# A change to a kernel

A Trainium2 kernel in Tile. Each change is traced through the code before it is run; then its result is given, and at the end why.

## The inputs

From the reference program:

~~~python
kernel_name = 'mk_gnn_resnorm_d1_gnn_r8_608c05'
~~~

The reference program's inputs, by name, type and shape:

~~~text
x: float32 [6250, 256]
src: int32 [200000]
dst: int32 [200000]
L0_gnn_W_gc: float32 [256, 256]
L0_gnn_b_gc: float32 [256]
L0_gnn_W_res: float32 [256, 256]
L0_gnn_b_res: float32 [256]
L0_gnn_Wg: float32 [256, 64]
L0_gnn_bg: float32 [64]
L0_gnn_w1: float32 [64, 256, 512]
L0_gnn_b1: float32 [64, 512]
L0_gnn_w2: float32 [64, 512, 256]
L0_gnn_b2: float32 [64, 256]
L0_gnn_gamma: float32 [256]
L0_gnn_beta: float32 [256]
~~~

## The kernel

This version passes the check below. Parts that the changes do not touch are left out, as marked.

~~~python
from contextlib import ExitStack
import concourse.bass as bass
import concourse.tile as tile
from concourse import mybir
from concourse.bass import ds
from concourse.masks import make_identity
from concourse._compat import with_exitstack
F32 = mybir.dt.float32
F32R = mybir.dt.float32r
BF16 = mybir.dt.bfloat16
FP16 = mybir.dt.float16
I32 = mybir.dt.int32
# ... lines 13 to 16 left out
PSUM = bass.MemoryType.PSUM
# ... lines 18 to 20 left out
PE_E = mybir.EngineType.PE
# ... lines 22 to 24 left out
NT = N // TP
D = 256
H = 512
E = 64
CAP = 1024
BN_EPS = 1e-5
LN_EPS = 1e-5
NE = 200000
NGR = 1568
NGU = -(-NE // 128)
WIN = 128
ACW = N + WIN
PAD = 16384
FAR = float(1 << 20)
BIG = 1024.0
EXACT = 2048.0
MAGIC = 12582912.0
LEAD = 76.0
PAIRS = 8
MARGIN = 48
SIZES = ((2, 416), (5, 384), (7, 320), (12, 288), (22, 256), (31, 224), (40, 192), (46, 160), (64, 128))
FIRST = max(s for r, s in SIZES)
MOST = -(-FIRST // 128)
HAVE = [max(r for r, s in SIZES if s > 128 * k) for k in range(1, MOST)]
ENDS = [r + sum(min(r, h) for h in HAVE) for r in HAVE]
COLS = E + sum(HAVE)
FULL = CAP // 128
STEP = 16384.0
AHEAD = 4
EARLY = 4
OPENING, SECOND = 40, 80
def _place(r):
    return r + sum(min(r, h) for h in HAVE), 1 + sum(r < h for h in HAVE), next(s for a, s in SIZES if r < a)
SYNCED = mybir.DependencyInfo(mybir.DependencyClass.Sync, mybir.DependencyReason.DATA)
def _node(g):
    return N * min(1.0, g * 128 / NE) ** 2
def _plan():
    def density(g):
        return NE / (2.0 * (N * max(_node(g), 0.5)) ** 0.5)
    def spread(g, k):
        return _node(g + k) - _node(g) + (4.2 * (128.0 * k) ** 0.5 / density(g + k) if k else 0.0)
    def span(g, k):
        return 1.0 + spread(g, k)
    def fits(g, k, w, n):
        return span(g + (n - 1) * k, k) <= w and spread(g, (n - 1) * k) + 1.0 + w <= WIN
    def cost(k, w, n):
        return max(16.5 + n * k * (0.03 + w * 0.0208), 6.0 + n * (0.2 + w * 0.03), 9.5 + n * (0.17 + k * (0.15 + w * 0.014)))
    dense, g, pe = [], 0, 0.0
    while 16.0 + 1.03 * (pe + (NGU - g) * 0.265) < (NGU - g) * 1.77:
        best = None
        for w in range(2, 11):
            for k in range(1, 12):
                n = 1
                while fits(g, k, w, n + 1):
                    n += 1
                if not fits(g, k, w, n):
                    continue
                n = min(n, (OPENING if g == 0 else SECOND if g < 2 * SECOND else NGU) // k)
                if g == 0 and n * k < OPENING - 4:
                    continue
                c = (cost(k, w, n) if g else n * (0.17 + k * (0.15 + w * 0.014))) - 0.265 * n * k
                if best is None or c / (n * k) < best[0]:
                    best = (c / (n * k), k, w, n)
        _, k, w, n = best
        dense.append((g, k, w, n))
        g += n * k
        pe += cost(k, w, n)
    gather = []
    while g < NGU:
        k = 1
        while g + k < NGU and span(g, k + 1) <= WIN:
            k += 1
        gather.append((g, k))
        g += k
    return dense, gather, pe
DENSE, GATHER, DENSE_PE = _plan()
GD = GATHER[0][0]
ND = len(DENSE)
WMAX = max(c[2] for c in DENSE)
NPM = -(-max(c[3] for c in DENSE) // 8) * 8
# ... lines 105 to 110 stand in the diff
BELOW = [max(0, int(_node(c[0]) - MARGIN) // TP) for c in DENSE]
ABOVE = [NT] + [-(-int(_node(c[0]) + WIN + MARGIN) // TP) for c in GATHER[:-1]]
LOW = [b * TP for b in BELOW] + [0] * len(GATHER)
HIGH = [N] * ND + [a * TP - WIN for a in ABOVE[1:]] + [N]
@with_exitstack
def gnn_moe_kernel(ctx, tc, x_in, src, dst, bases, nexts, firsts, parts, lasts, runs, W_gc, b_gc, W_res, b_res, Wg, bg, w1, b1, w2, b2,
                   gamma, beta, out):
    nc = tc.nc
    V, S, G, T = nc.vector, nc.scalar, nc.gpsimd, nc.tensor
    def floor_div(o, v, by):
        V.tensor_scalar(o, v, 1.0 / by, 0.5 / by - 0.5, op0=ALU.mult, op1=ALU.add)
        V.tensor_scalar(o, o, MAGIC, MAGIC, op0=ALU.add, op1=ALU.subtract)
    def node_rows(ap, t0, n):
        return ap[t0 * TP:(t0 + n) * TP, :].rearrange("(t p) d -> p t d", p=TP)
    def node_dma(eng, to_sbuf, tile_ap, rows):
        for a, b in ((0, 112), (112, TP)):
            if to_sbuf:
                eng.dma_start(out=tile_ap[a:b], in_=rows[a:b])
            else:
                eng.dma_start(out=rows[a:b], in_=tile_ap[a:b])
    def bcast_rows(ap, n):
        return ap.rearrange("(o d) -> o d", o=1).to_broadcast([n, ap.shape[0]])
    def f32(ap):
        return ap.bitcast(F32)
    dram = ctx.enter_context(tc.tile_pool(name="dram", bufs=1, space=DRAM))
    h_dram = dram.tile([N + 1, 2 * D], F32, name="h_dram")
    z_dram = dram.tile([ACW, D + 2], F32, name="z_dram")
    r_dram = dram.tile([N, D], F32, name="r_dram")
    x_dram = dram.tile([N, D], F32, name="x_dram")
    mis_dram = dram.tile([128, NGR], F32, name="mis_dram")
    y_dram = dram.tile([2 * N + 128 * COLS, D], F32, name="y_dram")
    const = ctx.enter_context(tc.tile_pool(name="const", bufs=1))
    ident = const.tile([128, 128], F32, name="ident")
    make_identity(nc, ident)
    iota_f = const.tile([128, 128], F32, name="iota_f")
    G.iota(iota_f, pattern=[[1, 128]], base=0, channel_multiplier=0,
           allow_small_or_imprecise_dtypes=True)
    iota_h = const.tile([128, NT * WMAX], FP16, name="iota_h")
    for a in range(0, NT * WMAX, 128):
        b = min(a + 128, NT * WMAX)
        V.tensor_scalar(iota_h[:, a:b], iota_f[:, :b - a], float(a), None, op0=ALU.add)
    iota_2 = const.tile([128, 128, 2], BF16, name="iota_2")
    V.tensor_copy(iota_2, iota_f[:, :, None].to_broadcast([128, 128, 2]))
    pidx = const.tile([128, 1], F32, name="pidx")
    G.iota(pidx, pattern=[[0, 1]], base=0, channel_multiplier=1,
           allow_small_or_imprecise_dtypes=True)
    top = const.tile([TP, NT, 2], F32, name="top")
    topi = const.tile([TP, NT, 2], U32, name="topi")
    bsum = const.tile([TP, D], F32, name="bsum")
    wgate = const.tile([128, 2, E], F32, name="wgate")
    bgate = const.tile([TP, E], F32, name="bgate")
    with tc.tile_pool(name="edges", bufs=1) as ep, ExitStack() as later:
        srcg = ep.tile([128, NGR - GD], I32, name="srcg")
        nc.scalar.dma_start(out=srcg, in_=src[:, GD:])
        key = ep.tile([128, GD], F32, name="key")
        keyg = ep.tile([128, NGR - GD], FP16, name="keyg")
        lo_b = ep.tile([128, LG], BF16, name="lo_b")
        okc = ep.tile([128, ND], F32, name="okc")
        places = ep.tile([ND, NPM], I32, name="places")
        base_i = ep.tile([1, NC], I32, name="base_i")
        step_i = ep.tile([1, ND], I32, name="step_i")
        shift = ep.tile([128, NC + 1], F32, name="shift")
        okd = ep.tile([128, 1], F32, name="okd")
        s_out = ep.tile([TP, NT], F32, name="s_out")
        some = ep.tile([1, 1], I32, name="some")
        redo = ep.tile([1, 1], I32, name="redo")
        def pairs(t, c0, n, m):
            return t[:, c0:c0 + n].rearrange("p (c r) -> p c r", r=2)[:, :, None, :] \
                .to_broadcast([128, n // 2, m, 2])
        def hot_pairs(o, t, c0, n, m):
            V.tensor_tensor(o, pairs(t, c0, n, m),
                            iota_2[:, None, :m, :].to_broadcast([128, n // 2, m, 2]), ALU.is_equal)
        hrow = ep.tile([TP, NT, 2 * D], F32R, name="hrow")
        manual = later.enter_context(ExitStack())
        manual.enter_context(tc.manual_schedule())
        nmis = ep.tile([128, 3], F32, name="nmis")
        held_by = nmis[:, 2:3]
        off_place = ep.tile([1, 1], F32, name="off_place")
        with tc.tile_pool(name="late", bufs=1) as lp, tc.tile_pool(name="both", bufs=2) as bp, \
                tc.tile_pool(name="deg", bufs=1) as dp, tc.tile_pool(name="hot", bufs=2) as hp, \
                tc.tile_pool(name="ld", bufs=2) as ld, \
                tc.tile_pool(name="ps_deg", bufs=1, space=PSUM) as ps_deg, \
                tc.tile_pool(name="ps_a", bufs=2, space=PSUM) as ps_a:
# ... lines 194 to 211 left out
            part = dp.tile([128, 2, ND], F32, name="part")
            G.dma_start(out=part, in_=parts.rearrange("p (k c) -> p k c", k=2))
# ... lines 214 to 249 left out
            for k, values in enumerate((LOW, HIGH)):
                c = 0
                while c < NC:
                    m = 1
                    while c + m < NC and values[c + m] == values[c]:
# ... lines 255 to 288 left out
            def windows():
# ... lines 290 to 299 left out
                V.tensor_tensor(pos, part[:, 0, :], first[:, :ND], ALU.subtract)
                G.tensor_tensor(okc, okc, first[:, :ND], ALU.subtract)
                G.tensor_tensor(okc, okc, rows_w[:, 0, :], ALU.add)
                G.tensor_tensor(part[:, 1, :], part[:, 1, :], part[:, 0, :], ALU.subtract)
            def off_parts():
                V.tensor_tensor(away[:, 0, :], part[:, 1, :], rows_w[:, 0, :], ALU.is_gt)
                V.tensor_scalar(away[:, 1, :], part[:, 1, :], 0.0, None, op0=ALU.is_lt)
# ... lines 307 to 365 left out
                c0 = i * CG
                hot_row = hp.tile([128, CG // 2, 64, 2], BF16, name="hot_row")
                hot_pairs(hot_row, row_b, c0, CG, 64)
                hot_col = hp.tile([128, CG // 2, 2 * NT, 2], BF16, name="hot_col")
                hot_pairs(hot_col, col_b, c0, CG, 2 * NT)
                if i == 2:
                    split(HEAD, NGR)
                    G.tensor_tensor(following[:, :GD], following[:, :GD], base, ALU.subtract)
                    V.scalar_tensor_tensor(upmost, following[:, :GD], 0.0, wide, op0=ALU.add, op1=ALU.min)
                    for g, h, w in wides:
                        S.activation(wide[:, g:h], hi_b[:, g:h], AF.Copy, scale=0.5 * w)
                    G.dma_start(out=dstf, in_=dst)
                    windows()
                if i == 3:
                    nc.sync.dma_start(out=bsum, in_=bcast_rows(b_gc, TP))
                    nc.sync.dma_start(out=bres, in_=bcast_rows(b_res, TP))
                    nc.sync.dma_start(out=wgate, in_=Wg.rearrange("(k p) d -> p k d", p=128))
                    nc.sync.dma_start(out=bgate, in_=bcast_rows(bg, TP))
                if i == 8:
                    G.tensor_tensor(bsum, bsum, bres, ALU.add)
                if i in masks:
                    masks[i]()
                if i == 12:
                    placed()
                turned(i + 1)
                for c in range(CG):
                    r = c % 2
                    T.matmul(degp[64 * r:64 * r + 64, :], hot_row[:, c // 2, :, r],
                             hot_col[:, c // 2, :, r], start=(c0 + c < 2), stop=(c0 + c >= NGR - 2))
                if i < NGR // CG - 1:
                    project(i)
                if i < YR // 2:
                    zero_rows(2 * i, 2)
                if i == 48:
                    zero_rows(YR - 1, 1)
                    nc.sync.dma_start(out=y_dram[128 * YR:2 * N, :], in_=zeros[:2 * N - 128 * YR, :D])
                if i == 6:
                    for k in range(2):
                        nc.scalar.dma_start(out=h_dram[N:N + 1, k * D:(k + 1) * D], in_=zeros[0:1, :D])
                    nc.scalar.dma_start(out=z_dram[6272:ACW, :], in_=zeros[:ACW - 6272, :])
                if i % 6 == 0 and 6 <= i <= 42:
                    r = i // 6 * 7
                    nc.scalar.dma_start(out=z_dram[0:6272, :].rearrange("(p r) d -> p r d", p=128)[:, r - 7:r, :],
                                        in_=zeros[:, None, :].to_broadcast([128, 7, D + 2]))
                if i >= 8:
                    for f, a, bias in off[2 * (i - 8):2 * (i - 8) + 2]:
                        f(*a, bias=bias)
                if i == 7:
                    S.activation(keyg[:, NGU - GD:], dstf[:, NGU:], AF.Copy)
                if i == NGR // CG - 1:
                    S.activation(kd[:, :1], ones[:, :1], AF.Sqrt)
            dsb = dp.tile([128, D], F32, name="dsb", tag="some")[:, :2 * NT]
            V.tensor_copy(dsb, degp)
            pd = ps_a.tile([TP, NT], F32, name="pd", tag="pt")
            for k in range(2):
                T.matmul(pd, fold[:, k, :], dsb[:, k::2], start=(k == 0), stop=(k == 1))
            off_parts()
            V.tensor_scalar_max(s_out, pd, 1.0)
            S.activation(s_out, s_out, AF.Sqrt)
            dmax = dp.tile([TP, 1], F32, name="dmax")
            V.tensor_reduce(dmax, pd, AX.X, ALU.max)
            off_windows()
            V.reciprocal(s_out, s_out)
            V.tensor_reduce(bad, away_all, AX.X, ALU.max)
            V.scalar_tensor_tensor(dmax, bad[:TP], 2.0 * EXACT, dmax, op0=ALU.mult, op1=ALU.max)
            V.scalar_tensor_tensor(kc, unfit, -4096.0, kc, op0=ALU.mult, op1=ALU.add)
            V.tensor_tensor(key[:, :NOW], kc[:, :NOW], wide[:, :NOW], ALU.add)
            off_limits()
            V.tensor_scalar(okc, okc, pidx, None, op0=ALU.is_ge)
            project(NT - 2)
            project(NT - 1)
            pdm = ps_a.tile([128, TP], F32, name="pdm", tag="pt")
            T.transpose(pdm, dmax.to_broadcast([TP, 128]), ident[:TP, :TP])
            V.tensor_reduce(okd, pdm, AX.X, ALU.max)
            V.tensor_scalar(okd, okd, EXACT, None, op0=ALU.is_le)
            V.tensor_scalar(okc, okc, okd, None, op0=ALU.mult)
            V.tensor_tensor(key[:, NOW:], kc[:, NOW:], wide[:, NOW:], ALU.add)
        def add_to_nodes(res, idx):
            G.indirect_dma_start(out=z_dram[:, :], out_offset=bass.IndirectOffsetOnAxis(ap=idx, axis=0),
                                 in_=res, in_offset=None, compute_op=ALU.add)
# ... lines 446 to 454 stand in the diff
                clear.memset(f32(counts[i][:, t0:t0 + 10, :]), 0.0)
            NR = 8
            ring = []
            for i in range(NR):
                r = rp.tile([128, 2 * D + 2], F32R, name=f"r{i}")
                G.memset(f32(r[:, 2 * D:2 * D + 1]), 1.0)
                G.memset(f32(r[:, 2 * D + 1:]), 0.0)
                ring.append(r)
            def fetch(r, idx):
                G.indirect_dma_start(out=f32(r[:, :2 * D]), out_offset=None, in_=h_dram[:, :],
                                     in_offset=bass.IndirectOffsetOnAxis(ap=idx, axis=0))
            def add_rows(pg, r, hot, first, last):
                T.matmul(pg, hot, r[:, D:], start=first, stop=False)
                T.matmul(pg[:, :D], hot, r[:, :D], start=False, stop=last)
            def rows_of(col, name):
                to = rsp.tile([WIN, WIN], F32, name=name)
                V.tensor_scalar(to, iota_f, shift[:, col:col + 1], None, op0=ALU.is_equal)
                return to
            def sums_done(res, c):
                row = nc.values_load(base_i[0:1, c:c + 1], engines=(SP_E,), min_val=0, max_val=N,
                                     skip_runtime_bounds_check_because="at most N")
                nc.sync.dma_start(out=z_dram[ds(row, WIN), :], in_=res)
            ends_met = {}
            live = {"carry": []}
            banks = [ps_s.tile([128, 512], F32, name=f"sm{i}") for i in range(2)]
            def halves(t):
                for u in (t - 1, t):
                    S.activation(hrow[:, u, :D], f32(hrow[:, u, D:2 * D]), AF.Copy, scale=s_out[:, u:u + 1])
                for u in (t - 1, t):
                    V.scalar_tensor_tensor(hrow[:, u, D:2 * D], f32(hrow[:, u, D:2 * D]), s_out[:, u:u + 1],
                                           f32(hrow[:, u, :D]), op0=ALU.mult, op1=ALU.subtract)
                if t % 5 == 4 or t % 10 == 5:
                    n = 6 if t % 10 == 5 else 4
                    node_dma(nc.sync, False, f32(hrow[:, t + 1 - n:t + 1, :]), node_rows(h_dram, t + 1 - n, n))
            def left_edges():
                V.tensor_sub(nmis[:, 0:1], nmis[:, 0:1], nmis[:, 1:2])
                V.tensor_add(nmis[:, 0:1], nmis[:, 0:1], held_by)
                V.tensor_sub(nmis[:, 0:1], nmis[:, 0:1], okd)
                pn = banks[1][0:1, :128]
                T.transpose(pn, nmis[:, 0:1], ident)
                spare = xs.tile([TP, 2], F32, name="s_in")
                nm, again = spare[0:1, 0:1], spare[0:1, 1:2]
                V.tensor_reduce(nm, pn, AX.X, ALU.max)
                V.tensor_scalar(again, nm, 1.0, off_place, op0=ALU.add, op1=ALU.max)
                V.tensor_scalar(again, again, 1.0, None, op0=ALU.min)
                V.tensor_copy(redo, again)
                V.tensor_scalar(nm, nm, 1.0, float(NGU), op0=ALU.add, op1=ALU.mult)
                V.tensor_scalar(nm, nm, float(NGU), None, op0=ALU.min)
                V.tensor_copy(some, nm)
            groups = [(c, j, i) for c, (g0, k, w, n) in enumerate(DENSE) for j in range(n) for i in range(k)]
            hots, los = {}, {}
            lo_bufs = [hc.tile([128, PAIRS // 2, 128, 2], BF16, name=f"lo{i}", bufs=1) for i in range(2)]
            for b in lo_bufs:
                G.memset(b[:, :, TP:, :], 0.0)
                G.memset(b[:, :, TP:TP + 1, :], 1.0)
            row_sums = [cp.tile([NT, WIN], F32R, name=f"row_sums{i}") for i in range(2)]
            two = cp.tile([NT, 2], F32R, name="two")
            G.memset(f32(two), 1.0)
            def lo_of(q):
                if q * PAIRS < GD:
                    los[q] = lo_bufs[q % 2]
                    hot_pairs(los[q][:, :, :TP, :], lo_b, q * PAIRS, PAIRS, TP)
            def hot_of(q):
                if q >= len(groups):
                    return
                m = NT * DENSE[groups[q][0]][2]
                hots[q] = hc.tile([128, m], BF16, name="hotk", bufs=HOTS, padded_shape=[128, NT * WMAX])
                V.tensor_scalar(hots[q], iota_h[:, :m], key[:, q:q + 1], None, op0=ALU.is_equal)
            def count(g):
                c, j, i = groups[g]
                g0, k, w, n = DENSE[c]
                if i == 0:
                    live["pc"] = ps_c.tile([128, 512], F32, name="pc")
                r = g % PAIRS
                pc = live["pc"][:, :NT * w]
                T.matmul(pc, los[g // PAIRS][:, r // 2, :, r % 2], hots.pop(g), start=(i == 0),
                         stop=(i == k - 1))
                if i == k - 1:
                    if j % 8 == 0:
                        _, live["at"] = nc.values_load_multi_w_load_instructions(
                            places[c:c + 1, j:j + 8], engines=(ACT_E, DVE_E), min_val=0, max_val=WIN - w,
                            skip_runtime_bounds_check_because="clipped to what the window leaves")
                    carried(1)
                    at, pc = live["at"][j % 8], pc.rearrange("p (t w) -> p t w", w=w)
                    if j == 0:
                        live["adds"], live["carry"], live["puts"] = [], [], []
                    if c == 0 and j == 0:
                        live["puts"].append(S.copy(counts[0][:, :, :w], pc).ins)
                    else:
                        if j == 0:
                            step = nc.values_load(step_i[0:1, c:c + 1], engines=(DVE_E,), min_val=0, max_val=WIN - 1,
                                                  skip_runtime_bounds_check_because="clipped to the window")
                            put = S.copy(counts[c % 2][:, :, 1:w], pc[:, :, 1:])
                            to, had = counts[c % 2][:, :, 0:1], counts[(c - 1) % 2][:, :, ds(step, 1)]
                        else:
                            put = S.copy(counts[c % 2][:, :, 1:][:, :, ds(at, w - 1)], pc[:, :, 1:])
                            to = had = counts[c % 2][:, :, ds(at, 1)]
                        for a in live["adds"]:
                            tc.declare_no_dep(put.ins, a, reason="other columns of the window")
                        live["carry"].append((to, pc[:, :, 0:1], had, j))
                        live["puts"].append(put.ins)
                if g % PAIRS == 1:
                    lo_of(g // PAIRS + 1)
                hot_of(g + HOTS - 1)
                if i == k - 1 and j == n - 1:
                    carried(0)
            def carried(but):
# ... lines 562 to 569 stand in the diff
                sm, ok = banks[c % 2], okc[:, c:c + 1]
# ... lines 571 to 577 stand in the diff
                    S.activation(live["resd"][:, D:], by, AF.Copy, scale=ok)
                if t == NT - 1:
                    res = live["resd"]
                    S.activation(res[:, :D], sm[:, D:], AF.Copy, scale=ok)
                    V.scalar_tensor_tensor(res[:, :D], sm[:, :D], ok, res[:, :D], op0=ALU.mult, op1=ALU.add)
                    ends_met["dense"] = res
                    if c < ND - 1:
                        sums_done(res, c)
            def last_rows():
                pw, res = banks[(ND - 1) % 2][:, :D + 2], ends_met["dense"]
                T.matmul(pw, rows_of(ND, "overd"), ends_met["gather"], start=True, stop=True)
                V.tensor_tensor(res, pw, res, ALU.add)
                sums_done(res, ND - 1)
            made = {"below": 0, "above": NT, "gathered": len(GATHER)}
            def x_load(rows_z, rows_r, n):
                z = xs.tile([TP, 2, D + 2], F32, name="z")
                xr = xs.tile([TP, 2, D], F32, name="xr2")
                node_dma(nc.sync, True, z[:, :n, :], rows_z)
                node_dma(nc.sync, True, xr[:, :n, :], rows_r)
                return z, xr
            def x_make(z, xr, n, rows_x):
                s_in = xs.tile([TP, 2], F32, name="s_in")
                def roots():
                    V.tensor_scalar_max(s_in[:, :n], z[:, :n, D], 1.0)
                    S.activation(s_in[:, :n], s_in[:, :n], AF.Sqrt)
                def biased():
                    V.tensor_tensor(xr[:, :n, :], xr[:, :n, :], bsum[:, None, :].to_broadcast([TP, n, D]), ALU.add)
                    V.reciprocal(s_in[:, :n], s_in[:, :n])
                def scaled(u):
                    V.scalar_tensor_tensor(xr[:, u, :], z[:, u, :D], s_in[:, u:u + 1], xr[:, u, :],
                                           op0=ALU.mult, op1=ALU.add)
                    if u == n - 1:
                        node_dma(nc.sync, False, xr[:, :n, :], rows_x)
                return [roots, biased] + [lambda u=u: scaled(u) for u in range(n)]
            def x_turn(bank, xr, n):
                for u in range(n):
                    for k in range(2):
                        T.transpose(bank[:, (2 * u + k) * TP:(2 * u + k + 1) * TP], xr[:, u, k * 128:(k + 1) * 128],
                                    ident[:TP, :TP])
                xT = xs.tile([128, 4 * TP], F32, name="xT", bufs=1)
                S.copy(xT[:, :2 * n * TP], bank[:, :2 * n * TP])
                return xT
            def x_logits(bank, xT, n):
                for u in range(n):
                    for k in range(2):
                        T.matmul(bank[:TP, u * E:(u + 1) * E], xT[:, (2 * u + k) * TP:(2 * u + k + 1) * TP],
                                 wgate[:, k, :], start=(k == 0), stop=(k == 1))
            def x_top(bank, n, to, toi):
                logit = xs.tile([TP, 2, E], F32, name="logit", bufs=1)
                best = xs.tile([TP, 2, 8], F32, name="best")
                besti = xs.tile([TP, 2, 8], U32, name="besti")
                def biased():
                    V.tensor_tensor(logit[:, :n, :], bank[:TP, :n * E].rearrange("p (t e) -> p t e", t=n),
                                    bgate[:, None, :].to_broadcast([TP, n, E]), ALU.add)
                def largest():
                    for u in range(n):
                        V.max(out=best[:, u, :], in_=logit[:, u, :])
                def places():
                    for u in range(n):
                        V.max_index(out=besti[:, u, :], in_max=best[:, u, :], in_values=logit[:, u, :])
                def copied():
                    V.tensor_copy(to, best[:, :n, :2])
                    V.tensor_copy(toi, besti[:, :n, :2])
                return [biased, largest, places, copied]
            def x_next(c):
                below, above = BELOW[c], ABOVE[made["gathered"]] if made["gathered"] < len(GATHER) else NT
                if below - made["below"] >= 2:
                    t0 = made["below"]
                    made["below"] += 2
                elif made["above"] - above >= 2:
                    made["above"] -= 2
                    t0 = made["above"]
                else:
                    return
                live["x"] = (t0, *x_load(node_rows(z_dram, t0, 2), node_rows(r_dram, t0, 2), 2))
            def x_step(c, t):
                bank = banks[(c + 1) % 2]
                twice = c >= ND - 2
                u = (t - 10) % 18 if twice else t - 10
                if u == 0 and "x" in live:
                    t0, z, xr = live["x"]
                    live["steps"] = x_make(z, xr, 2, node_rows(x_dram, t0, 2))
                if u in (0, 2, 4, 6) and live.get("steps"):
                    live["steps"].pop(0)()
                if u == 10:
                    now = live.pop("x", None)
                    if now:
                        live["xT"] = (now[0], x_turn(bank, now[2], 2))
                    if c and (c, t) != (ND - 1, 38):
                        x_next(c)
                if u == (13 if twice else 22) and "xT" in live:
                    x_logits(bank, live["xT"][1], 2)
                if u == (14 if twice else 26) and "xT" in live:
                    t0 = live.pop("xT")[0]
                    live["steps"] = x_top(bank, 2, top[:, t0:t0 + 2, :], topi[:, t0:t0 + 2, :])
                if u in ((14, 15, 16, 17) if twice else (26, 28, 30, 32)) and live.get("steps"):
                    live["steps"].pop(0)()
            def dense():
                def of_one_hots(c):
                    g0, k, w, n = DENSE[c]
                    return n * (0.17 + k * (0.15 + 0.014 * w)) + 4.0
                lo_of(0)
                made_of = 1
                for q in range(HOTS - 1):
                    hot_of(q)
                    if q % 3 == 2:
                        halves(made_of)
                        made_of += 2
                S.activation(counts[0][:, NT - 10:, :], iota_f[:, None, :].to_broadcast([128, 10, WIN]), AF.Copy, scale=0.0)
                g, n = 0, DENSE[0][1] * DENSE[0][3]
                for g in range(n):
                    yield of_one_hots(0) / n, lambda g=g: count(g)
                    if g % 4 == 3:
                        yield 1.0, lambda t=made_of: halves(t)
                        made_of += 2
                for c in range(ND):
                    todo, us = {}, 0.0
                    if c < ND - 1:
                        g0, k, w, n = DENSE[c + 1]
                        us = max(0.021 + 0.0208 * w, (of_one_hots(c + 1) - 12.6) / (n * k),
                                 (n * (0.2 + w * 0.03) + 5.0 - 12.6) / (n * k))
                        for j in range(n):
                            todo.setdefault(1 + j * 42 // n, []).extend(range(g0 + j * k, g0 + j * k + k))
                    for t in range(NT):
                        for g in todo.get(t, []):
                            yield us, lambda g=g: count(g)
                        if c == 0 and t % 2 == 0 and made_of < NT:
                            yield 1.0, lambda t=made_of: halves(t)
                            made_of += 2
                            if made_of > NT:
                                yield 0.0, lambda: first_rows()
                        if c == 0 and t == 45:
                            yield 0.0, lambda: left_edges()
                        yield 0.22, lambda c=c, t=t: multiply(c, t)
                        if 10 <= t < 46:
                            yield 0.04, lambda c=c, t=t: x_step(c, t)
            work = list(dense())
            rows = [(i, g) for i, (g0, k) in reversed(list(enumerate(GATHER))) for g in range(g0, g0 + k)]
            every = (sum(us for us, _ in work) - LEAD - 5.0) / len(rows)
            HB = 4
            batch = {}
            def hot_rows(n):
                if n >= len(rows):
                    return
                i, g = rows[n]
                m = min(HB, GATHER[i][0] + GATHER[i][1] - g)
                hot = hg.tile([128, HB, WIN], F32R, name="hot")
                V.tensor_tensor(hot[:, :m, :], keyg[:, g - GD:g - GD + m, None].to_broadcast([128, m, WIN]),
                                iota_f[:, None, :].to_broadcast([128, m, WIN]), ALU.is_equal)
                for u in range(m):
                    batch[n + u] = (hot[:, u, :], n + m if u == 0 else None)
            def gather(n):
                i, g = rows[n]
                g0, k = GATHER[i]
                if g == g0:
                    live["pg"] = ps_g.tile([WIN, D + 2], F32, name="pg")
                hot, further = batch.pop(n)
                if further is not None:
                    hot_rows(further)
                top = i == len(GATHER) - 1
                add_rows(live["pg"], ring[n % NR], hot, g == g0, top and g == g0 + k - 1)
                if n + NR < len(rows):
                    fetch(ring[n % NR], srcg[:, rows[n + NR][1] - GD:rows[n + NR][1] - GD + 1])
                if g == g0 and not top:
                    live["overg"] = rows_of(ND + i + 1, "overg")
                if g == g0 + k - 1:
                    if not top:
                        T.matmul(live["pg"], live["overg"], ends_met["gather"], start=False, stop=True)
                    res = rsp.tile([WIN, D + 2], F32, name="resg")
                    S.copy(res, live["pg"])
                    sums_done(res, ND + i)
                    ends_met["gather"] = res
                    made["gathered"] = i
            def first_rows():
# ... lines 752 to 764 stand in the diff
            manual.close()
            n_redo = nc.values_load(redo, min_val=0, max_val=1,
                                    skip_runtime_bounds_check_because="a flag")
            ge = later.enter_context(tc.tile_pool(name="gen", bufs=1))
            again = later.enter_context(tc.For_i(0, n_redo, 1))
            n_groups = nc.values_load(some, min_val=0, max_val=NGU,
                                      skip_runtime_bounds_check_because="all groups or none")
            with tc.For_i(0, n_groups, 1) as gi:
                ends = ge.tile([128, 2], F32, name="ends")
                nc.sync.dma_start(out=ends[:, 0:1], in_=mis_dram[:, ds(gi, 1)])
                G.dma_start(out=ends[:, 1:2], in_=dst[:, ds(gi, 1)])
                V.tensor_add(ends[:, 0:1], ends[:, 0:1], ends[:, 1:2])
                V.tensor_scalar(ends[:, 1:2], ends[:, 0:1], 4.0 * FAR, -4.0 * FAR, op0=ALU.is_ge,
                                op1=ALU.mult)
                unfit = ge.tile([128, 1], F32, name="unfit")
                V.tensor_scalar(unfit, okd, -1.0, 1.0, op0=ALU.mult, op1=ALU.add)
                V.scalar_tensor_tensor(ends[:, 0:1], ends[:, 1:2], unfit, ends[:, 0:1],
                                       op0=ALU.mult, op1=ALU.add)
                V.tensor_scalar(ends[:, 0:1], ends[:, 0:1], FAR, None, op0=ALU.min)
                V.tensor_scalar(ends[:, 1:2], ends[:, 0:1], float(N), None, op0=ALU.is_lt)
                V.tensor_mul(ends[:, 1:2], ends[:, 1:2], ends[:, 0:1])
                sidx = ge.tile([128, 1], I32, name="sidx")
                nc.sync.dma_start(out=sidx, in_=src[:, ds(gi, 1)])
                pe = ps_c.tile([128, 2, 128], F32, name="pe", tag="pc", padded_shape=[128, 2, 256])
                for k in range(2):
                    T.transpose(pe[:, k, :], ends[:, k:k + 1].to_broadcast([128, 128]), ident)
                low = ge.tile([128, 2], F32, name="low")
                V.tensor_reduce(low[:, 0:1], pe[:, 0, :], AX.X, ALU.min)
                V.tensor_reduce(low[:, 1:2], pe[:, 1, :], AX.X, ALU.max)
                num = ge.tile([128, 1], F32, name="num")
                V.tensor_sub(num, low[:, 1:2], low[:, 0:1])
                V.tensor_scalar(num, num, float(WIN), 0.0, op0=ALU.add, op1=ALU.max)
                floor_div(num, num, WIN)
                numi = ge.tile([1, 1], I32, name="numi")
                V.tensor_copy(numi, num[0:1, :])
                start = ge.tile([128, 1], F32, name="start")
                V.tensor_copy(start, low[:, 0:1])
                n_win = nc.values_load(numi, min_val=0, max_val=N // WIN + 1,
                                       skip_runtime_bounds_check_because="counted from the node numbers")
                with tc.For_i(0, n_win, 1):
                    at = ge.tile([128, 1], F32, name="at")
                    V.tensor_sub(at, ends[:, 0:1], start)
                    zi = ge.tile([128, 1], I32, name="zi")
                    V.tensor_scalar(zi, pidx, start, None, op0=ALU.add)
                    pg = ps_g.tile([WIN, D + 2], F32, name="pg")
                    fetch(ring[0], sidx)
                    hot = hg.tile([128, WIN], F32R, name="hot_e", tag="hot", padded_shape=[128, HB * WIN])
                    V.tensor_scalar(hot, iota_f, at, None, op0=ALU.is_equal)
                    add_rows(pg, ring[0], hot, True, True)
                    res = rsp.tile([WIN, D + 2], F32, name="res_e", tag="resg")
                    S.copy(res, pg)
                    add_to_nodes(res, zi)
                    V.tensor_scalar(start, start, float(WIN), None, op0=ALU.add)
            with tc.For_i(0, NT, 1) as ti:
                def rows_at(ap):
                    return ap[0:N, :].rearrange("(t p) d -> t p d", p=TP)[ds(ti, 1)].rearrange("t p d -> p t d")
                z, xr = x_load(rows_at(z_dram), rows_at(r_dram), 1)
                for run in x_make(z, xr, 1, rows_at(x_dram)):
                    run()
                x_logits(banks[1], x_turn(banks[0], xr, 1), 1)
                most = ge.tile([TP, 1, 2], F32, name="most")
                mosti = ge.tile([TP, 1, 2], U32, name="mosti")
                for run in x_top(banks[1], 1, most, mosti):
                    run()
                V.tensor_copy(top[:, ds(ti, 1), :], most)
                V.tensor_copy(topi[:, ds(ti, 1), :], mosti)
            later.close()
            left_over = (made["below"], made["above"])
    ones = ctx.enter_context(tc.tile_pool(name="onepool", bufs=1)).tile([128, 128], F32, name="ones")
    V.memset(ones, 1.0)
    b1T = ctx.enter_context(tc.tile_pool(name="b1pool", bufs=1)).tile([128, 4, E], F32, name="b1T")
    xpool = ctx.enter_context(tc.tile_pool(name="xpool", bufs=1))
    x = xpool.tile([TP, NT, D], F32, name="x")
    rpool = ctx.enter_context(tc.tile_pool(name="route", bufs=1))
    ids = rpool.tile([128, COLS], I32, name="ids")
    dest = rpool.tile([128, COLS], I32, name="dest")
    gates = rpool.tile([TP, 2, NT], F32, name="gates")
    c0 = rpool.tile([TP, D], F32, name="c0")
    order = rpool.tile([1, E], I32, name="order")
    nleft = rpool.tile([1, 1], I32, name="nleft")
# ... lines 845 to 852 left out
    rtp = tc.tile_pool(name="rt", bufs=1)
# ... lines 854 to 889 left out
    with tc.tile_pool(name="xw", bufs=1) as xw, tc.tile_pool(name="xl", bufs=3) as xl, \
            tc.tile_pool(name="xt", bufs=4) as xt, \
            tc.tile_pool(name="ps_x", bufs=3, space=PSUM) as ps_x:
# ... lines 893 to 897 left out
        both = [rt.tile([TP, E, n], BF16, name=f"both{k}") for k, n in enumerate((NA, NB))]
# ... lines 899 to 976 left out
    with tc.using_default_side("right"):
        wp = ctx.enter_context(tc.tile_pool(name="wt", bufs=3))
        gx = ctx.enter_context(tc.tile_pool(name="gx", bufs=8))
# ... lines 980 to 1014 left out
    with tc.tile_pool(name="ps_r", bufs=1, space=PSUM) as ps_r, tc.manual_schedule(engines={PE_E}):
# ... lines 1016 to 1057 left out
        while n > 2:
# ... lines 1059 to 1119 left out
    with tc.tile_pool(name="rt2", bufs=2) as rt2, \
            tc.tile_pool(name="ps_id", bufs=1, space=PSUM) as ps_id, \
            tc.tile_pool(name="ps_l", bufs=1, space=PSUM) as ps_l:
# ... lines 1123 to 1132 left out
    fpool = ctx.enter_context(tc.tile_pool(name="fpool", bufs=1))
# ... lines 1134 to 1138 left out
    with tc.tile_pool(name="ex", bufs=2) as xp, \
            tc.tile_pool(name="ps_t", bufs=1, space=PSUM) as ps_t, \
            tc.tile_pool(name="ps_h", bufs=4, space=PSUM) as ps_h, \
            tc.tile_pool(name="ps_y", bufs=2, space=PSUM) as ps_y:
        written = []
        def free_of_last(w):
# ... lines 1145 to 1147 left out
            if n > AHEAD and not last:
                for u in written[-AHEAD:-1]:
                    tc.declare_no_dep(w, u, reason="different rows of y_dram")
                tc.add_manual_dep(w, written[-AHEAD - 1].name, SYNCED, reason="the fourth write before")
            if last:
                for u in written[-AHEAD - 1:-1]:
                    tc.add_manual_dep(w, u.name, SYNCED, reason="all writes before")
# ... lines 1155 to 1189 left out
                py = ps_y.tile([128, D], F32, name="py")
# ... lines 1191 to 1211 left out
        def slotted():
            rows = [rows_in(columns(ids, e), slots_of_turn[e]) for e in range(EARLY)]
            xgTs = [turned_in(rows[0], slots_of_turn[0])]
            hTs = []
            for e in range(-1, E):
                if e >= 0:
                    ahead(e)
                if 0 <= e < E - EARLY:
                    rows.append(rows_in(columns(ids, e + EARLY), slots_of_turn[e + EARLY]))
# ... lines 1221 to 1228 left out
                if e + 2 < E:
                    xgTs.append(turned_in(rows[e + 2], slots_of_turn[e + 2]))
# ... lines 1231 to 1258 left out
        with tc.For_i(0, n_left, 1), tc.tile_pool(name="all", bufs=1) as ap:
# ... lines 1260 to 1279 left out
    with tc.tile_pool(name="fin", bufs=1) as fp, tc.tile_pool(name="gat", bufs=8) as gp, \
            tc.tile_pool(name="fl", bufs=2) as fl, \
            tc.tile_pool(name="ps_m", bufs=1, space=PSUM) as ps_m, tc.manual_schedule():
# ... lines 1283 to 1312 left out
        part = {}
# ... lines 1314 to 1322 left out
        def sums(t0, n):
# ... lines 1324 to 1328 left out
            part[t0] = lm
        def squares(t0, n):
            ssq = fl.tile([TP, 5], F32, name="ssq", bufs=3)
            for t in range(n):
                sq = fl.tile([TP, D], F32, name="sq2")
                S.activation(sq, x[:, t0 + t, :], AF.Square, bias=part[t0][:, t:t + 1],
                             accum_out=ssq[:, t:t + 1])
            S.activation(ssq[:, :n], ssq[:, :n], AF.Sqrt, scale=1.0 / D, bias=eps[:, 0:1])
            part["ssq", t0] = ssq
        def rows_out(t0, n):
            rs, lm = part.pop(("ssq", t0)), part.pop(t0)
# ... lines 1340 to 1400 left out
~~~

## The check

Each version is built for the chip and then run in the instruction-level simulator with its race detector on. The run must end, and the outputs must be finite and agree with the reference within bounds. A version can fail by a data race, a semaphore race, a deadlock, NaN or inf, wrong values, a read of memory that it has not written, or a refusal by the build. The simulator fills memory that was never written with NaN and refuses most reads of bytes that still belong to an earlier tile. Tile gives a tile its slot at its first write; tiles of one tag take their slots in the order in which the code first writes them, while other ready work may be reordered; a deadlock over slots is found when the kernel is built. The race detector takes semaphore waits and drains, with what follows from them, as order. Queue order serves between TensorE's matmuls and transposes, except in the row-tile case below; on another engine it does not order a compute instruction's write after an earlier compute instruction's read, whatever the distance. It also counts as data races, when nothing orders them, two engines on one PSUM bank and 32-partition quadrant, reads included; two matmuls from different row tiles of one tiling mode into one bank and quadrant; and two Pool instructions in which different Q7 cores both read or both write the same 16 partitions, the cores being counted from each operand's start partition. A wait on an engine's compute instruction covers its earlier compute instructions. Most reads of SBUF or PSUM bytes last written under another tensor's name are refused, padding included.

## Change 1, to the kernel above

~~~diff
--- before.py
+++ after.py
@@ -105,6 +105,7 @@
 NC = ND + len(GATHER)
 LG = -(-GD // 32) * 32
 HOTS = 7
+HOLD = 1.5
 LONG = 31
 RUNS = 112
 RUN_COLS = -(-GD // RUNS)
@@ -446,9 +447,9 @@
         with tc.tile_pool(name="xs", bufs=1) as xs, tc.tile_pool(name="hotg", bufs=2) as hg, \
                 tc.tile_pool(name="res", bufs=1) as rsp, tc.tile_pool(name="rows", bufs=1) as rp, \
                 tc.tile_pool(name="hotc", bufs=2) as hc, tc.tile_pool(name="cnt", bufs=1) as cp, \
-                tc.tile_pool(name="ps_c", bufs=4, space=PSUM) as ps_c, \
+                tc.tile_pool(name="ps_c", bufs=5, space=PSUM) as ps_c, \
                 tc.tile_pool(name="ps_s", bufs=1, space=PSUM) as ps_s, \
-                tc.tile_pool(name="ps_g", bufs=2, space=PSUM) as ps_g:
+                tc.tile_pool(name="ps_g", bufs=1, space=PSUM) as ps_g:
             counts = [cp.tile([128, NT, WIN], F32R, name=f"counts{i}") for i in range(2)]
             for i, t0, clear in [(0, t0, c) for t0, c in zip(range(0, NT - 10, 10), (V, G, V, G))] + \
                     [(1, t0, G) for t0 in range(0, NT, 10)]:
@@ -562,8 +563,9 @@
                 while len(live["carry"]) > but:
                     to, more, had, j = live["carry"].pop(0)
                     add = V.tensor_tensor(to, more, f32(had), ALU.add).ins
-                    tc.add_manual_dep(add, live["puts"][j].name, SYNCED, reason="its bank, and the column of the part in front")
-                    for a in live["puts"][j + 1:]:
+                    if j:
+                        tc.add_manual_dep(add, live["puts"][j - 1].name, SYNCED, reason="the column of the part in front")
+                    for a in live["puts"][j:]:
                         tc.declare_no_dep(add, a, reason="columns behind it")
                     live["adds"].append(add)
             def multiply(c, t):
@@ -571,7 +573,7 @@
                 T.matmul(sm, counts[c % 2][:TP, t, :], hrow[:, t, :], start=(t == 0), stop=(t == NT - 1))
                 if t == 1:
                     nc.sync.dma_start(out=f32(row_sums[c % 2]), in_=f32(counts[c % 2][TP:TP + 1, :, :]))
-                if t == NT - 3:
+                if t == 30:
                     live["resd"] = rsp.tile([WIN, D + 2], F32, name="resd")
                     by = banks[(c + 1) % 2][:, 2 * D - 2:]
                     T.matmul(by, row_sums[c % 2], two, start=True, stop=True)
@@ -752,13 +754,15 @@
                 for n in range(NR):
                     fetch(ring[n], srcg[:, rows[n][1] - GD:rows[n][1] - GD + 1])
                 hot_rows(0)
-            now, n = 0.0, 0
+            now, held, n = 0.0, 0.0, 0
             for us, run in work:
                 run()
                 now += us
-                while n < len(rows) and now > LEAD + n * every:
+                while n < len(rows) and now > max(LEAD + n * every, held):
                     gather(n)
                     n += 1
+                    if n < len(rows) and rows[n][0] != rows[n - 1][0]:
+                        held = now + HOLD
             for n in range(n, len(rows)):
                 gather(n)
             last_rows()
~~~

### Trace

1. The diff, hunk by hunk.
- Hunk 1 adds the Python constant `HOLD = 1.5`.
- Hunk 2 sets the PSUM pool `ps_c` (tag `pc`) from 4 to 5 slots and `ps_g` (tag `pg`) from 2 to 1.
- Hunk 3, in `carried`: the Sync edge from the VectorE `add` to `live["puts"][j]` becomes an edge to `puts[j - 1]`, only for j > 0. The `declare_no_dep` range now starts at `j`, not `j + 1`. It touches the bank of `pc`, `counts[0]`, `counts[1]`, ScalarE and VectorE.
- Hunk 4 moves the `resd` allocation, the matmul into `by` and its ScalarE copy from `t == NT - 3` to `t == 30`. It touches `banks[(c + 1) % 2]`, `row_sums`, `two` and tag `resd`.
- Hunk 5 adds `held`, which delays in trace order the first `gather(n)` of each new gather chunk.

2. Do the PSUM pools still fit? `pc` is `[128, 512]` F32, 2048 bytes per partition, one bank. The tile `pe` shares tag `pc` with `padded_shape=[128, 2, 256]`, also 2048 bytes. `sm0` and `sm1` take one bank each. `pg` is `[128, 258]` F32, 1032 bytes, padded to one bank. Before: 4 + 2 + 2 = 8. After: 5 + 2 + 1 = 8 banks, the whole of PSUM and no more.

3. Does one `pg` slot cycle? A chunk's `pg` is first written by `add_rows(live["pg"], ...)` at `g == g0`. The previous `pg` is last read by `S.copy(res, live["pg"])`, traced at the end of the previous chunk. That copy needs the single `resg` slot, whose earlier tile is read last by `T.matmul(live["pg"], live["overg"], ends_met["gather"], ...)`, traced just before the copy, and by the DMA in `sums_done`. Every release depends on instructions traced earlier than the waiting write, so no cycle forms. The `pg` in the inner `For_i` is written, copied to `res` and freed within one trip.

4. Hunk 3: who touches a `pc` bank after the last matmul of a part? ScalarE: `put = S.copy(counts[c % 2][:, :, 1:w], pc[:, :, 1:])` for j = 0, or `S.copy(counts[c % 2][:, :, 1:][:, :, ds(at, w - 1)], pc[:, :, 1:])` for j > 0. VectorE: `add = V.tensor_tensor(to, more, f32(had), ALU.add)` with `more = pc[:, :, 0:1]`. Both read all 128 partitions of one tile, so one bank and all four quadrants. The columns differ: column 0 of each group of w for VectorE, columns 1 to w − 1 for ScalarE.

5. Do different columns help? The Trainium skill, "PSUM — Partial Sum Buffer", states that two engines on one bank and quadrant collide, a ScalarE read against a VectorE read included, whether the bytes are the same or disjoint. The check counts this pairing as a data race, reads included. So `add` of part j and `puts[j]` need an order.

6. Run chunk c = 0 by hand. The plan demands n·k ≥ `OPENING - 4` = 36 with k ≤ 11, so n ≥ 4.
- j = 0: `puts = [put0]`, nothing is carried.
- j = 1: `carried(1)` finds an empty list. put1 is traced; `carry = [1]`, `puts = [put0, put1]`.
- j = 2: part 2's matmuls are traced, then `carried(1)` finds length 1 and does nothing. put2 is traced; `carry = [1, 2]`.
- j = 3: `carried(1)` pops part 1. add1 reads the `pc` of part 1, with `puts = [put0, put1, put2]`.
Before the change add1 waited on put1, with the reason "its bank, and the column of the part in front", and was freed from `puts[2:]` only. After the change add1 waits on put0, and `tc.declare_no_dep(add, a, ...)` runs over `puts[1:]`, which removes any tracked edge to put1, the reader of the same bank.

7. Does another path order add1 after put1? The waits of add1: put0, part 1's matmuls, and earlier writers of `counts[0]`. Those writers include `S.activation(counts[0][:, NT - 10:, :], ...)`, which is traced before put0. A wait on put0 covers earlier ScalarE instructions, not the later put1. The VectorE neighbours in front are `hot_of` and `lo_of`, which wait on TensorE readers of `hotk` and `lo_bufs`. Those matmuls wait on ScalarE only for a `pc` slot, and with 5 slots parts 0 to 4 may take fresh ones. The scalar_tensor_tensor in `halves` reads `hrow[:, u, :D]` from a ScalarE activation: a `halves` call traced between put1 and add1 would carry a ScalarE wait past put1. It runs every 4 groups in chunk 0, so the early adds of chunk 0 may be covered by chance.

8. The end of a chunk removes that chance. At `i == k - 1 and j == n - 1` the trace holds put(n−1), then at most `lo_of` and `hot_of`, then `carried(0)`. Before it `carry = [n−2, n−1]`. add(n−2) waits on put(n−3). add(n−1) waits on put(n−2) and is declared free of put(n−1). Between put(n−1) and add(n−1) VectorE runs `hot_of(g + 6)`, which waits for the slot of `hots[g − 1]`. It may also run `lo_of`, which waits on earlier matmuls. All those matmuls are traced before put(n−1) and cannot follow from it. In the other direction put(n−1) is traced first, and no wait of it names add(n−1). Both instructions become ready on the same `stop` matmul. Nothing orders them: ScalarE and VectorE read one bank in all quadrants. This is met at the end of chunk 0 at the latest and again in every chunk. For c > 0 and j = 0, `if j:` gives add0 no manual edge at all.

9. The SBUF side of hunk 3. `had = counts[c % 2][:, :, ds(at, 1)]` is the column that the part in front wrote, and the new edge to `puts[j - 1]` keeps that read ordered. put j starts one column behind `at`. The values stay right in the simulator; the loss is the bank order alone.

10. Hunk 4: `by` is columns 510 and 511 of `banks[(c + 1) % 2]`, and its matmul has `start=True`, clearing the written-bits of that bank. NT is left out; `x_step` runs for 10 ≤ t < 46. Is a group open there at t = 30? `x_logits` runs at u = 22 (t = 32), or at u = 13 (t = 23 and t = 41) when `twice`. It opens and closes its groups inside one call, in TensorE order. At t = 28 with `twice` false or true, u is 18 or 0, so no turn falls there. `x_turn` falls at t = 20 and t = 38 and uses columns below 4·TP. Data in other columns is kept. `row_sums[c % 2]` is written by the DMA at `t == 1`, a tracked dependency. No `declare_no_dep` touches `banks`, so Tile's same-bank serialization stays in force. The single `resd` slot is freed by `sums_done(res, c)` of the chunk before, traced earlier.

11. Hunk 5 moves gathers later in trace order. `x_next` reads `made["gathered"]` at trace time, so its `z_dram` loads follow the stores traced so far. The closing `for n in range(n, len(rows))` issues any gather held back. `first_rows` still precedes the first gather, since `held` only raises the threshold.

12. Weighing. Banks total 8, the slots of `pg` and `resd` form no cycle, and hunks 4 and 5 keep their orders. Hunk 3 removes the one edge between the ScalarE `put` and the VectorE `add` on the same `pc` bank and declares the pair independent. Step 8 shows no substitute path on any schedule. The forecast is a data race, a PSUM bank conflict between two readers, in the first dense chunk.

Verdict before the run: it fails with a data race (chance of passing: 6 in 100).

### Result

The version failed with a data race.

~~~text
PsumBankConflict: PSUM bank conflict (core 0): DVE READ(pc_3106) and the earlier Activation READ(pc_3106) both use PSUM bank 1, partitions 0-31, and nothing orders them: the earlier instruction is Activation instruction #197 and engine DVE is only synchronized with Activation instructions through #196.
Prior Instruction I-3144 : ACT TensorCopy wait:S[PE_49]>=1808 out=[dt.float32r@counts0_2898_set:R[Activation_tmp_30257][[6400, 128], [128, 50], [1, 2]]] in=[dt.float32@pc_3106_set+1:[[512, 128], [3, 50], [1, 2]]]  update:S[Activation_49]++1
Current Instruction I-3148 : DVE TensorTensor wait:S[PE_49]>=1808 out=[dt.float32r@counts0_2898_set:R[DVE_tmp_30269][[6400, 128], [128, 50]]] in=[dt.float32@pc_3106_set:[[512, 128], [3, 50]], dt.float32@counts0_2898_set:R[DVE_tmp_30269][[6400, 128], [128, 50]]] op=AluOpType.add  update:S[DVE_49]++1
~~~

## Trying a fix

Steps 4 to 8 found this fault. ACT's `put` I-3144, instruction #197, and DVE's `add` I-3148 read `pc_3106` in bank 1; both wait only for `PE_49` at 1808, and DVE knows ACT through #196. The repair must restore the edge to `puts[j]`.

~~~diff
--- before.py
+++ after.py
@@ -564,7 +564,6 @@
                     to, more, had, j = live["carry"].pop(0)
                     add = V.tensor_tensor(to, more, f32(had), ALU.add).ins
-                    if j:
-                        tc.add_manual_dep(add, live["puts"][j - 1].name, SYNCED, reason="the column of the part in front")
-                    for a in live["puts"][j:]:
+                    tc.add_manual_dep(add, live["puts"][j].name, SYNCED, reason="its bank, and the column of the part in front")
+                    for a in live["puts"][j + 1:]:
                         tc.declare_no_dep(add, a, reason="columns behind it")
                     live["adds"].append(add)
~~~

Each `add` again waits for the `put` that reads its own bank, and that wait covers the earlier puts, so the column in front stays ordered too. The other hunks stay: 5 + 2 + 1 = 8 banks, one `pg` slot, the earlier `by` matmul and `held`. What remains is a second fault in those hunks that the race hid, most likely in left-out code that uses `left_over`. None shows in the printed lines, so a pass is likely. Chance of passing: 88 in 100.

The patched version passed the check.

The run confirms that the restored edge and range close the conflict in the simulator; it was not run on a chip. The patch cures the fault and adds no more order than the passing kernel had. It gives up all of hunk 3, and with it the overlap of the `add` with the ScalarE read of its own bank. The pool sizes, `t == 30` and `held` stay, tested together by this run and not one by one. The forecast's suspicion of code that uses `left_over` was a guess at left-out lines.

## Why change 1 failed

The rule comes from the Trainium skill, "PSUM — Partial Sum Buffer": two engines on one bank and quadrant collide, read against read and disjoint columns included. A chip would be harmed: an overlap raises `PSUM_COLLISION`, status 1004, and colliding reads mostly return wrong data (not run). Before the change, the Sync edge to `live["puts"][j]` and the range `[j + 1:]` protected these lines.

The trace in hindsight. Step 8 decided it, on steps 5 and 6, which hold. Step 4 is right for the parts that have an add, but its put for j = 0 is false for part 0 of chunk 0, whose put copies all of `pc` and which has no add. Step 7 left the early adds open; the reported pair is likely the chunk's last, so they were likely covered. Step 9's "The values stay right in the simulator" was not run for the failing version. Step 10 says that NT is left out, but `NT = N // TP` is printed and only `N` and `TP` are missing; the message gives NT = 50. It computed u at t = 28; at t = 30, u is 20 or 2, with neither turn nor logits. The patched version keeps the pool sizes, `t == 30` and `held`, which settles steps 2 and 3, and for the simulator only steps 10 and 11.

To carry over. When a change widens `declare_no_dep`, or moves or drops a manual Sync edge, between instructions on two different engines among TensorE, ScalarE and VectorE, check whether both access one PSUM bank and quadrant, by a read or a write: disjoint columns there still need an order. Test the last trip, where the fewest instructions stand between the two.
